# Two transformer layers: attention, attention experts, then 64 routed and shared experts

A Trainium2 kernel in Tile, and a series of changes to it. Each change is traced through the code, then its result is given.

The kernel keeps the four batches of `x` in SBUF and runs causal attention, four attention experts, a second attention layer, and a layer of 64 top-8 experts plus one shared expert. Work is written as Python generators whose yields decide how their instructions interleave; `run_attention` holds PE, DVE and Activation to code order through `manual_schedule(engines=IN_ORDER)`, and `layer1_ffn` holds PE alone. `route0` and `route1` rank the experts for each token and scatter rows to the DRAM tensors `xc` and `xs` with indirect DMAs on the GpSimd queue. In `layer1_ffn` the generators `shared`, `norm_last` and `experts` are advanced step by step in one loop, sharing PSUM pools of two slots (`ps3`) and four slots (`ps3m`). Dependencies between engines follow from the order in which the code emits accesses to a tile, and a slot goes back only after every access of its tile.

## The inputs

The reference program's inputs, by name, type and shape:

~~~text
L0_attn_x: float32 [4, 1024, 256]
L0_attn_w_attn: float32 [256, 768]
L0_attn_b_attn: float32 [768]
L0_attn_w_proj: float32 [256, 256]
L0_attn_b_proj: float32 [256]
L0_ffn_router_w: float32 [256, 4]
L0_ffn_router_b: float32 [4]
L0_ffn_wq: float32 [4, 256, 256]
L0_ffn_bq: float32 [4, 256]
L0_ffn_wk: float32 [4, 256, 256]
L0_ffn_bk: float32 [4, 256]
L0_ffn_wv: float32 [4, 256, 256]
L0_ffn_bv: float32 [4, 256]
L0_ffn_wo: float32 [4, 256, 256]
L0_ffn_bo: float32 [4, 256]
L1_attn_Wq: float32 [256, 256]
L1_attn_Wk: float32 [256, 256]
L1_attn_Wv: float32 [256, 256]
L1_attn_Wo: float32 [256, 256]
L1_ffn_gate_w: float32 [256, 64]
L1_ffn_shared_gate_w: float32 [256, 1]
L1_ffn_shared_gate_up_w: float32 [256, 1024]
L1_ffn_shared_down_w: float32 [512, 256]
L1_ffn_expert_gate_up_w: float32 [64, 256, 256]
L1_ffn_expert_down_w: float32 [64, 128, 256]
~~~

## The kernel

This version passes the check below. Parts that the changes do not touch are left out, as marked.

~~~python
from contextlib import ExitStack
import numpy as np
import concourse.bass as bass
import concourse.tile as tile
from concourse import mybir
from concourse.masks import make_identity
from concourse._compat import with_exitstack
F32 = mybir.dt.float32
BF16 = mybir.dt.bfloat16
U32 = mybir.dt.uint32
I32 = mybir.dt.int32
AF = mybir.ActivationFunctionType
ALU = mybir.AluOpType
AX = mybir.AxisListType
PSUM = bass.MemoryType.PSUM
DRAM = bass.MemoryType.DRAM
P = 128
B, T, C = 4, 1024, 256
H, HD = 16, 16
VW = HD + 1
NG = 4
NT = T // P
NTOK = B * T
E0 = 4
E1, TOPK, CAP = 64, 8, 128
I1, IS = 128, 512
EPS = 1e-5
NEG = -1.0e12
ROW_BIAS = 16
ROW_MAX = 17
GAP = 4
XW = C + E1 + 1
NROW = NTOK + CAP
NSLOT = E1 * CAP
IN_ORDER = {getattr(mybir.EngineType, e) for e in ("PE", "DVE", "Activation")}
class Kernel:
    def __init__(self, ctx, tc, ins, out):
        self.tc, self.nc, self.ins, self.out = tc, tc.nc, ins, out
        nc = self.nc
        self.const = ctx.enter_context(tc.tile_pool(name="const", bufs=1))
        self.xpool = ctx.enter_context(tc.tile_pool(name="x", bufs=1))
        self.npool = ctx.enter_context(tc.tile_pool(name="xnT", bufs=2))
        self.small = ctx.enter_context(tc.tile_pool(name="small", bufs=2))
# ... lines 44 to 46 left out
        for b in range(B):
            t = self.xpool.tile([P, NT, C], F32, tag=f"x{b}", name=f"x{b}")
            queue = nc.scalar if b else nc.sync
            queue.dma_start(out=t, in_=ins["x"][b].rearrange("(i p) c -> p i c", p=P))
            self.x.append(t)
        self.ident = self.const.tile([P, P], F32, tag="ident", name="ident")
        make_identity(nc, self.ident)
        self.z = self.const.tile([P, NTOK // P], F32, tag="z", name="z")
    def norm(self, b, ps, rows=None, pool=None):
        nc = self.nc
        x = self.x[b]
        mv = self.small.tile([P, NT, 2], F32, tag="mv", name="mv")
        for i in range(NT):
            st = self.small.tile([P, 6], F32, tag="st", name="st")
            nc.vector.bn_stats(st, x[:, i, :])
            nc.vector.bn_aggr(mv[:, i, :], st)
            if i == 3:
                yield
        rstd = self.small.tile([P, NT], F32, tag="rstd", name="rstd")
        nc.vector.tensor_scalar(rstd, mv[:, :, 1], EPS, None, ALU.add)
        yield
        nc.scalar.activation(rstd, rstd, AF.Sqrt)
        yield
        nc.vector.reciprocal(rstd, rstd)
        shift = self.small.tile([P, NT], F32, tag="shift", name="shift")
        nc.vector.scalar_tensor_tensor(shift, mv[:, :, 0], -1.0, rstd, ALU.mult, ALU.mult)
        xnT = (pool or self.npool).tile([P, 2, T], F32, tag="xnT", name="xnT")
        for h in range(2):
            if rows is None:
                part, here = self.new_rows(4), range(4)
            elif h == 0:
                part, here = rows, range(NT)
            else:
                here = ()
            for i in here:
                k = 4 * h + i
                nc.gpsimd.tensor_scalar(
                    part[:, i, 0:C], x[:, k, :], rstd[:, k : k + 1], shift[:, k : k + 1],
                    ALU.mult, ALU.add,
                )
            yield
# ... lines 88 to 90 left out
            pt = ps.tile([P, 2, 4, P], F32, tag="s", name="pt")
            for q in range(4):
                for c in range(2):
                    nc.tensor.transpose(
                        pt[:, c, q, :], part[:, (4 * h if rows is not None else 0) + q, c * P : (c + 1) * P],
                        self.ident,
                    )
# ... lines 98 to 101 left out
    def open_attention(self, ctx):
        tc, nc = self.tc, self.nc
        self.ps = ctx.enter_context(tc.tile_pool(name="ps", bufs=2, space=PSUM))
        self.ps_m = ctx.enter_context(tc.tile_pool(name="ps_m", bufs=3, space=PSUM))
        self.ps_av = ctx.enter_context(tc.tile_pool(name="ps_av", bufs=1, space=PSUM))
        self.qk = ctx.enter_context(tc.tile_pool(name="qk", bufs=3))
        self.pp = ctx.enter_context(tc.tile_pool(name="pp", bufs=6))
        self.p2 = ctx.enter_context(tc.tile_pool(name="p2", bufs=2))
        held = ctx.enter_context(tc.tile_pool(name="held", bufs=1))
        self.v_buf, self.mx_buf = [], []
        for k in range(2):
            v = held.tile([P, NT, H * VW + 32 - VW], F32, tag=f"v{k}", name=f"v{k}")
            nc.gpsimd.memset(v, 1.0)
            self.v_buf.append(v)
            m = held.tile([P, 4, 4, 32], F32, tag=f"mx{k}", name=f"mx{k}")
            nc.vector.memset(m, 0.0)
            self.mx_buf.append(m)
        self.n_v = self.n_mx = 0
        self.ident_b = held.tile([P, P], BF16, tag="ident_b", name="ident_b")
        nc.vector.tensor_copy(self.ident_b, self.ident)
        self.mask_kq = held.tile([P, P], BF16, tag="mask_kq", name="mask_kq")
        nc.gpsimd.memset(self.mask_kq, 0.0)
        nc.gpsimd.affine_select(
            self.mask_kq, self.mask_kq, pattern=[[1, P]], compare_op=ALU.is_ge, fill=NEG, base=0,
            channel_multiplier=-1,
        )
        self.mask = held.tile([P, P], F32, tag="mask", name="mask")
        nc.gpsimd.memset(self.mask, 0.0)
        nc.gpsimd.affine_select(
            self.mask, self.mask, pattern=[[-1, P]], compare_op=ALU.is_ge, fill=NEG, base=0,
            channel_multiplier=1,
        )
    def next_v(self):
        self.n_v += 1
        return self.v_buf[self.n_v % 2]
    def project(self, w, g, xnT, name, n=NT):
        nc = self.nc
        pt = self.ps.tile([P, 2, 512], F32, tag="s", name=name)
# ... lines 140 to 150 left out
    def project_v(self, w, xnT, v, n=NT):
        nc = self.nc
        for h in range((n + 3) // 4):
            m = min(4, n - 4 * h)
            pt = self.ps.tile([P, 4, C], F32, tag="s", name="pv")
# ... lines 156 to 170 left out
    def out_bias(self, pool, tag, bv, bo, wo):
        nc = self.nc
        col = self.p2.tile([P, 2], F32, tag="bcol", name="bcol")
        nc.sync.dma_start(out=col, in_=bv.rearrange("o (c p) -> p (o c)", p=P))
        rep = self.p2.tile([P, 2, P], F32, tag="brep", name="brep", bufs=1)
        nc.vector.tensor_copy(rep, col.unsqueeze(2).to_broadcast([P, 2, P]))
        row = self.p2.tile([P, C], F32, tag="brow", name="brow", bufs=1)
        nc.sync.dma_start(out=row, in_=bo.to_broadcast([P, C]))
        pb = self.ps_m.tile([P, 512], F32, tag="t", name="pbias")
        for c in range(2):
            nc.tensor.matmul(
                pb[:, 0:C], lhsT=rep[:, c, :], rhs=wo[:, c, :], start=(c == 0), stop=(c == 1)
            )
        out = pool.tile([P, C], F32, tag=tag, name="bias")
        nc.vector.tensor_tensor(out, pb[:, 0:C], row, ALU.add)
        return out
    def add_bias(self, b, bias):
        x = self.x[b]
        self.nc.gpsimd.tensor_tensor(x, x, bias.unsqueeze(1).to_broadcast([P, NT, C]), ALU.add)
# ... lines 190 to 209 left out
    def max_width(self, u, step, causal):
        q, half, _ = step
        k0, w = u["halves"][half]
        return u["q0"] + (q + 1) * P - k0 if causal and half == u["k"] else w
    def exp_from(self, u, kt, causal):
        return max(0, kt * P - u["q0"]) if causal else 0
    def next_max(self, u, b, causal):
        left = u["left"]
        if b is None:
            return left.pop(0)
        o, (kt, pair) = b
        width = o["nq"] * P - self.exp_from(o, kt, causal)
        best = min(
            left, key=lambda s: (s[2] == pair, abs(self.max_width(u, s, causal) - width))
        )
        left.remove(best)
        return best
    def both(self, a, b, causal):
        nc = self.nc
        masks, after = [], []
        if a is not None:
# ... lines 231 to 235 left out
            s = self.ps.tile([P, 2, 512], F32, tag="s", name="s1")
# ... lines 237 to 245 left out
            mx = u["mx"][:, q, 2 * pair : 2 * pair + 2, half]
            def maxima(s=s, w=w, diag=causal and half == u["k"]):
                if diag:
                    d = s[:, :, w - P : w]
                    nc.vector.tensor_tensor(
                        d, d, self.mask.unsqueeze(1).to_broadcast([P, 2, P]), ALU.add
                    )
                nc.vector.tensor_reduce(mx, s[:, :, 0:w], AX.X, ALU.max)
            after.append(maxima)
        if b is not None:
# ... lines 256 to 260 left out
            e = self.pp.tile([P, 2, 512], F32, tag="e", name="e")
            u["es"].setdefault(kt, {})[pair] = e, q0
            for jj in range(2):
                r = 32 * (2 * pair + jj)
                t = self.ps_m.tile([P, 512], F32, tag="t", name="s2")
# ... lines 266 to 287 left out
    def set_max(self, u):
# ... lines 289 to 297 left out
        pm = self.ps_m.tile([P, 512], F32, tag="t", name="pm")
# ... lines 299 to 305 left out
    def times_v(self, u, kt, half):
        nc = self.nc
        first = kt == u["kts"][0]
        if first and half == 0:
            u["av"] = self.ps_av.tile([P, 512], F32, tag="av", name="av")
# ... lines 311 to 328 left out
    def divide(self, u):
        nc = self.nc
        g, nq, i0 = u["g"], u["nq"], u["q0"] // P
        avs = self.p2.tile([P, 512], F32, tag="avs", name="avs")
        nc.scalar.copy(avs[:, 0 : nq * P], u["av"][:, 0 : nq * P])
        yield
        pt = self.ps_m.tile([P, 4, 4, 32], F32, tag="t", name="py")
# ... lines 336 to 339 left out
        rec = self.p2.tile([P, 4, 4], F32, tag="rec", name="rec")
# ... lines 341 to 350 left out
    def project_out(self, y, wo, give, n=NT):
        nc = self.nc
        yield
        for h in range((n + 3) // 4):
            m = min(4, n - 4 * h)
            pt = self.ps.tile([P, 4, 2, P], F32, tag="s", name="pyT")
            for q in range(m):
                for c in range(2):
                    nc.tensor.transpose(
                        pt[:, q, c, :], y[:, 4 * h + q, c * P : (c + 1) * P], self.ident
                    )
            yT = self.pp.tile([P, 4, 2, P], F32, tag="e", name="yT")
            nc.scalar.copy(yT[:, 0:m], pt[:, 0:m])
            yield
            po = self.ps.tile([P, 4, C], F32, tag="s", name="po")
            for q in range(m):
                for c in range(2):
                    nc.tensor.matmul(
                        po[:, q, :], lhsT=yT[:, q, c, :], rhs=wo[:, c, :],
                        start=(c == 0), stop=(c == 1),
                    )
            give(4 * h, m, po[:, 0:m])
            yield
    def add_to_x(self, b):
        def give(i, m, po):
            xs = self.x[b][:, i : i + m, :]
            self.nc.vector.tensor_tensor(xs, po, xs, ALU.add)
        return give
    def run_attention(self, jobs, causal):
        with self.tc.manual_schedule(engines=IN_ORDER):
            self._run_attention(jobs, causal)
    def _run_attention(self, jobs, causal):
# ... lines 383 to 394 left out
        def begin(name, u, parts, now=False):
            if now:
                next(parts)
            running.append(parts)
            u[name] = parts
        def settle(parts):
            for _ in parts:
                pass
            if parts in running:
                running.remove(parts)
        def prepare(u):
            if "needs" in u["job"]:
                settle(u["job"]["needs"])
            yield from u["job"]["prepare"](u["job"])
        def divide(u):
            parts = self.divide(u)
            next(parts)
            yield
            if "y" not in u["job"]:
                if ended:
                    settle(ended[-1])
                u["job"]["y"] = self.p2.tile([P, NT, C], F32, tag="y", name="y", bufs=1)
            yield from parts
        def make_qk(u):
            settle(next(o for o in units if o["job"] is u["job"])["prepare"])
            yield from u["job"]["make_qk"](u["job"], u["g"])
        def values(u):
            yield from u["job"]["values"](u["job"])
        def finish(u):
            for o in units:
                if o["job"] is u["job"]:
                    settle(o["divide"])
            yield from u["job"]["finish"](u["job"])
            if "then" in u["job"]:
                slow.append(u["job"]["then"])
# ... lines 430 to 445 left out
        for tick in range(len(ahead) + lead + 4):
# ... lines 447 to 452 left out
            if u is not None and "mx" not in u:
# ... lines 454 to 459 left out
                u["mx"] = self.p2.tile([P, 4, 4, 2], F32, tag="mx", name="mx")
# ... lines 461 to 491 left out
    def load_w(self, pool, name, src, width):
        t = pool.tile([P, 2, width], F32, tag=name, name=name)
        self.nc.sync.dma_start(out=t, in_=src.rearrange("(c p) n -> p c n", p=P))
        return t
    def load_row(self, pool, name, src):
        t = pool.tile([1, C], F32, tag=name, name=name)
        self.nc.sync.dma_start(out=t, in_=src)
        return t
    def layer0_attn(self):
# ... lines 501 to 506 left out
        bq = rp.tile([P, NG], F32, tag="a_bq", name="bq")
        bk = rp.tile([P, NG], F32, tag="a_bk", name="bk")
# ... lines 509 to 512 left out
        kc = self.p2.tile([P, T], F32, tag="kc", name="kc")
# ... lines 514 to 516 left out
        for b in range(B):
            def prepare(job, b=b):
                yield from self.norm(b, self.ps, self.new_rows())
                job["xnT"] = self.xnT_of[b]
                self.add_bias(b, bias)
            def values(job):
                job["v"] = self.next_v()
                yield from self.project_v(wv, job["xnT"], job["v"])
            def make_qk(job, g):
                qa = self.qk.tile([P, T], F32, tag="qa", name="qa")
                ka = self.qk.tile([P, T], F32, tag="ka", name="ka")
                job["qk", g] = qa, ka
                pq = self.project(wq, g, job["xnT"], "pq")
                nc.scalar.activation(
                    qa, pq, AF.Identity, bias=bq[:, g : g + 1], scale=0.25
                )
                yield
# ... lines 534 to 538 left out
            def finish(job, b=b):
                yield from self.project_out(job["y"], wo, self.add_to_x(b))
            jobs.append(dict(n=NT, prepare=prepare, make_qk=make_qk, values=values, finish=finish))
            jobs[b]["then"] = self.route0(b) if b else self.route_and_fill()
        self.run_attention(jobs, causal=True)
    def open_ffn(self, ctx):
        tc = self.tc
        self.r1 = ctx.enter_context(tc.tile_pool(name="r1", bufs=1))
        self.got = ctx.enter_context(tc.tile_pool(name="got", bufs=3))
        self.w1 = ctx.enter_context(tc.tile_pool(name="w1", bufs=2))
        dram = ctx.enter_context(tc.tile_pool(name="d1", bufs=1, space=DRAM))
        self.xc = [dram.tile([E0 * T, C], F32, tag=f"xc{b}", name=f"xc{b}") for b in range(B)]
        self.routed = {}
    def new_rows(self, n=NT):
        return self.rows.tile([P, n, C], F32, tag=f"rows{n}", name="rows")
    def ffn_constants(self):
        nc, ins, rp, fp = self.nc, self.ins, self.r1, self.f1
        self.rw = rp.tile([P, 2, E0], F32, tag="rw", name="rw")
        nc.sync.dma_start(out=self.rw, in_=ins["r_w"].rearrange("(c p) e -> p c e", p=P))
        self.rb = rp.tile([P, E0], F32, tag="rb", name="rb")
        nc.sync.dma_start(out=self.rb, in_=ins["r_b"].to_broadcast([P, E0]))
        self.tie = rp.tile([P, E0, E0], F32, tag="tie", name="tie")
        nc.gpsimd.memset(self.tie, 1.0)
# ... lines 562 to 565 left out
        self.f_bq = rp.tile([P, E0, NG], F32, tag="bq", name="bq")
        self.f_bk = rp.tile([P, E0, NG], F32, tag="bk", name="bk")
# ... lines 568 to 570 left out
        self.n_of = rp.tile([1, B, E0], F32, tag="n_of", name="n_of")
# ... lines 572 to 583 left out
        self.base = rp.tile([P, E0], F32, tag="base", name="base")
# ... lines 585 to 588 left out
        self.tiles = rp.tile([1, NT], F32, tag="tiles", name="tiles")
# ... lines 590 to 593 left out
        self.neg = rp.tile([P, 1], F32, tag="neg", name="neg")
        nc.sync.dma_start(out=self.neg, in_=ins["neg_rows"])
    def route0(self, b):
# ... lines 597 to 602 left out
        pl = self.ps_m.tile([P, 512], F32, tag="t", name="pl")
# ... lines 604 to 610 left out
        pr = sm.tile([P, NT, E0], F32, tag="pr", name="pr")
# ... lines 612 to 615 left out
        gt = sm.tile(square, F32, tag="gt", name="gt")
        nc.vector.tensor_tensor(gt, other, of, ALU.is_gt)
        eq = sm.tile(square, F32, tag="eq", name="eq")
# ... lines 619 to 621 left out
        rank = sm.tile([P, NT, E0], F32, tag="rank", name="rank")
        nc.vector.tensor_reduce(rank, gt, AX.X, ALU.add)
        mem = sm.tile([P, NT, E0], F32, tag="mem", name="mem")
        nc.vector.tensor_scalar(mem, rank, 1.5, None, ALU.is_lt)
        counts = sm.tile([P, NT + 1, E0], F32, tag="counts", name="counts")
# ... lines 627 to 632 left out
        pc = self.ps_m.tile([P, 512], F32, tag="t", name="pc")
# ... lines 634 to 645 left out
        cnt = rp.tile([P, E0], F32, tag=f"cnt{b}", name="cnt")
        nc.vector.tensor_copy(cnt, pc[:, nb : nb + E0])
        more = sm.tile([1, E0, NT], F32, tag="more", name="more")
# ... lines 649 to 653 left out
        at = sm.tile([P, NT, E0], F32, tag="at", name="at")
# ... lines 655 to 658 left out
        dest = rp.tile([P, NT, 2], U32, tag=f"dest{b}", name="dest")
        wt = rp.tile([P, NT, 2], F32, tag=f"wt{b}", name="wt")
        df = sm.tile([P, NT, 2], F32, tag="df", name="df")
        for k in range(2):
            for out, val in ((df, at), (wt, pr)):
                t = sm.tile([P, NT, E0], F32, tag="of_k", name="of_k")
                nc.vector.scalar_tensor_tensor(t, rank, float(k), val, ALU.is_equal, ALU.mult)
                nc.vector.tensor_reduce(out[:, :, k], t, AX.X, ALU.add)
        self.routed[b] = dict(cnt=cnt, dest=dest, wt=wt)
        yield
        sent = []
        for i in range(NT):
            for k in range(2):
                nc.vector.tensor_copy(dest[:, i, k : k + 1], df[:, i, k : k + 1])
                d = nc.gpsimd.indirect_dma_start(
                    out=self.xc[b][:, :],
                    out_offset=bass.IndirectOffsetOnAxis(ap=dest[:, i, k : k + 1], axis=0),
                    in_=rows[:, i, :], in_offset=None,
                )
                for o in sent:
                    self.tc.declare_no_dep(
                        d.ins, o.ins, reason="each token has its own places, and so its own rows"
                    )
                sent.append(d)
                yield
    def route_and_fill(self):
        yield from self.route0(0)
        nc, rows = self.nc, self.unfilled
        for e in range(0, E1, 4):
            nc.scalar.dma_start(
                out=self.xs[0][e * CAP : (e + 4) * CAP, :].rearrange("(e p) c -> p e c", p=P),
                in_=rows.unsqueeze(1).to_broadcast([P, 4, XW]),
            )
            yield
        zeros = rows[:, 0:C]
        for i in range(0, (B - 1) * NT, 6):
            nc.scalar.dma_start(
                out=self.sums[1][i * P : (i + 6) * P, :].rearrange("(i p) c -> p i c", p=P),
                in_=zeros.unsqueeze(1).to_broadcast([P, 6, C]),
            )
            yield
        for of, n in ((self.sums[0], (B - 1) * T), (self.sums[1], (B - 1) * T), (self.out, NTOK)):
            nc.scalar.dma_start(out=of[n:, :], in_=zeros)
        yield
    def softmax(self, out, logits, n):
        nc = self.nc
        m = self.small.tile([P, NT], F32, tag="sm_m", name="sm_m")
        nc.vector.tensor_reduce(m, logits, AX.X, ALU.max)
        nc.vector.tensor_tensor(out, logits, m.unsqueeze(2).to_broadcast([P, NT, n]), ALU.subtract)
        yield
        nc.scalar.activation(out, out, AF.Exp)
        yield
        nc.vector.tensor_reduce(m, out, AX.X, ALU.add)
        nc.vector.reciprocal(m, m)
        nc.vector.tensor_tensor(out, out, m.unsqueeze(2).to_broadcast([P, NT, n]), ALU.mult)
    def layer0_ffn(self):
        tc, nc, ins = self.tc, self.nc, self.ins
        nf = self.small.tile([1, E0], F32, tag="nf", name="nmax")
        nc.vector.tensor_reduce(nf, self.n_of.rearrange("o b e -> o e b"), AX.X, ALU.max)
        n_tiles = self.r1.tile([1, E0], I32, tag="n", name="n")
        nc.vector.tensor_copy(n_tiles, nf)
        def load(e):
            wp = self.w1
            return dict(
                q=self.load_w(wp, "wq", ins["f_wq"][e], 512),
                k=self.load_w(wp, "wk", ins["f_wk"][e], 512),
                v=self.load_w(wp, "wv", ins["f_wv"][e], C),
                o=self.load_w(wp, "wo", ins["f_wo"][e], C),
            )
        w = load(0)
        for e in range(E0):
            bias = self.out_bias(self.f1, f"bias{e}", ins["f_bv"][e], ins["f_bo"][e], w["o"])
            following = load(e + 1) if e + 1 < E0 else None
            count = nc.values_load(
                n_tiles[0:1, e : e + 1], min_val=0, max_val=NT,
                skip_runtime_bounds_check_because="a sum of NT comparisons",
            )
            for n in tc.Switch(count, NT + 1):
                jobs = [self.expert0(b, e, n, w, bias) for b in range(B)]
                if e == E0 - 1:
                    for b in range(B - 1):
                        jobs[b]["then"] = self.combine0(b)
                if n:
                    self.run_attention(jobs, causal=False)
                else:
                    for job in jobs:
                        for _ in job.get("then", ()):
                            pass
            w = following
    def expert0(self, b, e, n, w, bias):
        nc = self.nc
        cnt = self.routed[b]["cnt"]
        def prepare(job):
            rows = self.new_rows()
            nc.sync.dma_start(
                out=rows[:, 0:n],
                in_=self.xc[b][e * T : e * T + n * P, :].rearrange("(i p) c -> p i c", p=P),
            )
            kc = self.p2.tile([P, T], F32, tag="kc", name="kc")
# ... lines 758 to 767 left out
            xT = self.npool.tile([P, 2, T], F32, tag="xnT", name="xT")
            for h in range((n + 3) // 4):
                m = min(4, n - 4 * h)
                pt = self.ps.tile([P, 2, 4, P], F32, tag="s", name="pt")
# ... lines 772 to 782 left out
        def values(job):
            job["v"] = self.next_v()
            yield from self.project_v(w["v"], job["xnT"], job["v"], n)
        def make_qk(job, g):
            qa = self.qk.tile([P, T], F32, tag="qa", name="qa")
            ka = self.qk.tile([P, T], F32, tag="ka", name="ka")
# ... lines 789 to 800 left out
        def give(i, m, po):
            os = self.pp.tile([P, 4, C], F32, tag="e", name="os")
            nc.vector.tensor_tensor(
                os[:, 0:m], po, bias.unsqueeze(1).to_broadcast([P, m, C]), ALU.add
            )
            r0 = e * T + i * P
            nc.gpsimd.dma_start(
                out=self.xc[b][r0 : r0 + m * P, :].rearrange("(i p) c -> p i c", p=P), in_=os[:, 0:m]
            )
# ... lines 810 to 813 left out
    def combine0(self, b):
# ... lines 815 to 818 left out
        def add():
            i, g = got.pop(0)
            xs = self.x[b][:, i, :]
            for k in range(2):
                nc.vector.scalar_tensor_tensor(
                    xs, g[:, k, :], r["wt"][:, i, k : k + 1], xs, ALU.mult, ALU.add
                )
        for i in range(NT):
            g = self.got.tile([P, 2, C], F32, tag="g", name="g")
            for k in range(2):
                at = self.small.tile([P, 1], U32, tag="at_k", name="at_k", bufs=4)
# ... lines 830 to 842 left out
    def layer1_attn(self):
        tc, nc, ins = self.tc, self.nc, self.ins
        with tc.tile_pool(name="w2", bufs=1) as wp:
# ... lines 846 to 852 left out
            cos = wp.tile([P, T], F32, tag="cos", name="cos")
            sin = wp.tile([P, T], F32, tag="sin", name="sin")
            one = wp.tile([P, 1], F32, tag="one", name="one")
# ... lines 856 to 859 left out
            for b in range(B):
                def prepare(job, b=b):
                    yield from self.norm(b, self.ps)
                    job["xnT"] = self.xnT_of[b]
                def values(job):
                    job["v"] = self.next_v()
                    yield from self.project_v(wv, job["xnT"], job["v"])
                def make_qk(job, g):
                    xnT = job["xnT"]
                    qa = self.qk.tile([P, T], F32, tag="qa", name="qa")
                    ka = self.qk.tile([P, T], F32, tag="ka", name="ka")
                    job["qk", g] = qa, ka
                    for a, w, ws in ((qa, wq, wqs), (ka, wk, wks)):
                        t = self.p2.tile([P, T], F32, tag="kc", name="rot")
# ... lines 874 to 893 left out
    def open_moe(self, ctx):
        tc, nc, ins = self.tc, self.nc, self.ins
        wp = self.moe = ctx.enter_context(tc.tile_pool(name="m1", bufs=1))
        dram = ctx.enter_context(tc.tile_pool(name="dm", bufs=1, space=DRAM))
        self.xs = [
            dram.tile([NSLOT + n * T * TOPK, XW], F32, tag=f"xs{k}", name=f"xs{k}")
            for k, n in enumerate((B - 1, 1))
        ]
        self.sums = [
            dram.tile([(B - 1) * T + CAP, C], F32, tag=f"sum{k}", name=f"sum{k}") for k in range(2)
        ]
        self.xn_d = [dram.tile([P, 2, T], F32, tag=f"xn{b}", name=f"xn{b}") for b in range(B - 1)]
        self.gw = wp.tile([P, 2, E1 + 1], F32, tag="gw", name="gw")
# ... lines 907 to 912 left out
        self.before = wp.tile([P, P], F32, tag="before", name="before")
# ... lines 914 to 918 left out
        self.allones = wp.tile([P, P], F32, tag="allones", name="allones")
        nc.gpsimd.memset(self.allones, 1.0)
        self.first = wp.tile([P, E1], F32, tag="first", name="first")
# ... lines 922 to 925 left out
        self.full = wp.tile([1, 1], I32, tag="full", name="full")
        self.counts = wp.tile([P, NT + 1, E1], F32, tag="counts", name="counts")
        nc.vector.memset(self.counts[:, NT, :], 0.0)
    def temporary(self, name):
        return self.got.tile([P, 2, C], F32, tag="g", name=name).rearrange(
            "p k c -> p (k c)"
        ).rearrange("p (i e) -> p i e", e=E1)
    def empty(self, pool, spare):
        nc = self.nc
        empty = pool.tile([P, XW], F32, tag="empty", name="empty")
        nc.gpsimd.memset(empty, 0.0)
        nc.gpsimd.iota(
            empty[:, XW - 1 : XW], pattern=[[0, 1]], base=spare, channel_multiplier=1,
            allow_small_or_imprecise_dtypes=True,
        )
        return empty
    def half(self, of, b, h):
        r0 = b * T + h * 512
        return of[r0 : r0 + 512, :].rearrange("(q p) c -> p q c", p=P)
    def dispatch1(self, b):
# ... lines 946 to 948 left out
        rows = self.rows.tile([P, NT, XW], F32, tag="rowsx", name="rowsx")
# ... lines 950 to 953 left out
        if b == B - 2:
            self.sgu = self.xpool.tile([P, 2, 2 * IS], F32, tag="x0", name="sgu")
# ... lines 956 to 958 left out
            self.sdw = self.xpool.tile([P, IS // P, C], F32, tag="x1", name="sdw")
# ... lines 960 to 962 left out
            self.xn0 = self.xpool.tile([P, 2, T], F32, tag="x2", name="xn0")
            nc.sync.dma_start(out=self.xn0, in_=self.xn_d[0])
    def route1(self, b, rows, xnT, pm, temporary):
# ... lines 966 to 971 left out
        for h in range(2):
            pl = pm.tile([P, 512], F32, tag="t", name="pl")
            lg = pl[:, 0 : 4 * (E1 + 1)].rearrange("p (i e) -> p i e", e=E1 + 1)
            for q in range(4):
                i = 4 * h + q
                for c in range(2):
# ... lines 978 to 980 left out
                    )
            nc.vector.tensor_copy(pr[:, 4 * h : 4 * h + 4, :], lg[:, :, 0:E1])
            nc.vector.tensor_copy(self.z[:, b * NT + 4 * h : b * NT + 4 * h + 4], lg[:, :, E1])
            yield
        yield
        m = sm.tile([P, NT], F32, tag="sm_m", name="sm_m")
        wide = [P, NT, E1]
        nc.vector.tensor_reduce(m, pr, AX.X, ALU.max)
        nc.vector.tensor_tensor(pr, pr, m.unsqueeze(2).to_broadcast(wide), ALU.subtract)
        yield
        nc.scalar.activation(pr, pr, AF.Exp)
        yield
        yield
        nc.vector.tensor_reduce(m, pr, AX.X, ALU.add)
        nc.vector.reciprocal(m, m)
        nc.vector.tensor_tensor(pr, pr, m.unsqueeze(2).to_broadcast(wide), ALU.mult)
        yield
        mem = temporary("mem")
        v8 = sm.tile([P, NT, TOPK], F32, tag="v8", name="v8")
        for i in range(NT):
            nc.vector.max(v8[:, i, :], pr[:, i, :])
            nc.vector.match_replace(mem[:, i, :], v8[:, i, :], pr[:, i, :], -1.0)
            if i % 4 == 3:
# ... lines 1004 to 1009 left out
        total = sm.tile([P, NT], F32, tag="total", name="total")
        nc.vector.tensor_reduce(total, v8, AX.X, ALU.add)
        nc.vector.reciprocal(total, total)
        nc.vector.tensor_tensor(pr, pr, mem, ALU.mult)
        yield
        nc.vector.tensor_tensor(
            rows[:, :, C : C + E1], pr, total.unsqueeze(2).to_broadcast(wide), ALU.mult
        )
        yield
        yield
        pc = pm.tile([P, 512], F32, tag="t", name="pc")
# ... lines 1021 to 1026 left out
        )
        pce = pc.rearrange("p (i e) -> p i e", e=E1)
        nc.vector.scalar_tensor_tensor(mem, pce, float(CAP), mem, ALU.is_lt, ALU.mult)
        slot = temporary("slot")
        nc.vector.tensor_tensor(slot, pce, self.first.unsqueeze(1).to_broadcast(wide), ALU.add)
        nc.vector.tensor_tensor(slot, slot, mem, ALU.mult)
        yield
        last = b == B - 1
        none = sm.tile([P, NT, TOPK], F32, tag="none", name="none")
        nc.gpsimd.iota(
            none, pattern=[[P * TOPK, NT], [P, TOPK]],
            base=NSLOT + 1 + (0 if last else b * T * TOPK),
            channel_multiplier=1, allow_small_or_imprecise_dtypes=True,
        )
        s8 = sm.tile([P, NT, TOPK], F32, tag="s8", name="s8")
        for i in range(NT):
            nc.vector.max(s8[:, i, :], slot[:, i, :])
        lost = sm.tile([P, NT, TOPK], F32, tag="lost", name="lost")
        nc.vector.scalar_tensor_tensor(lost, s8, 0.5, none, ALU.is_lt, ALU.mult)
        nc.vector.tensor_tensor(lost, lost, s8, ALU.add)
        dest = sm.tile([P, NT, TOPK], U32, tag="dest", name="dest")
        yield
        if b == B - 2:
            pf = pm.tile([P, 512], F32, tag="t", name="pf")
            nc.tensor.matmul(
                pf[:, 0:E1], lhsT=self.allones, rhs=counts[:, NT, :], start=True, stop=True
            )
            least = sm.tile([P, 1], F32, tag="least", name="least")
            nc.vector.tensor_reduce(least, pf[:, 0:E1], AX.X, ALU.min)
            nc.vector.tensor_scalar(least, least, float(CAP), None, ALU.is_ge)
            nc.vector.tensor_copy(self.full, least[0:1, :])
        yield
        for i in range(NT):
            for k in range(TOPK):
                at = dest[:, i, k : k + 1]
                nc.vector.tensor_scalar(at, lost[:, i, k : k + 1], -1.0, None, ALU.add)
                d = nc.gpsimd.indirect_dma_start(
                    out=self.xs[int(last)][:, :],
                    out_offset=bass.IndirectOffsetOnAxis(ap=at, axis=0),
                    in_=rows[:, i, :], in_offset=None,
                )
                for o in self.sent:
                    self.tc.declare_no_dep(
                        d.ins, o.ins, reason="a slot is one token's; the rows behind are used once"
                    )
                self.sent.append(d)
                yield
    def shared_up(self, h, xnT, act):
        nc = self.nc
        xs = xnT[:, :, h * 512 : (h + 1) * 512]
        for f in range(IS // P):
            pgu = self.ps3.tile([P, 2, 512], F32, tag="s", name="pgu")
            for k in range(2):
                for c in range(2):
                    nc.tensor.matmul(
                        pgu[:, k, :],
                        lhsT=self.sgu[:, c, k * IS + f * P : k * IS + (f + 1) * P],
                        rhs=xs[:, c, :],
                        start=(c == 0),
                        stop=(c == 1),
                    )
            sl = self.p3.tile([P, 512], F32, tag="sl", name="sl")
            nc.scalar.activation(sl, pgu[:, 0, :], AF.Silu)
            nc.vector.tensor_tensor(act[:, f, :], sl, pgu[:, 1, :], ALU.mult)
            yield
    def shared_down(self, b, h, act, sig, to, add):
        nc = self.nc
        po = self.ps3.tile([P, 4, C], F32, tag="s", name="po3")
# ... lines 1095 to 1102 left out
        for q in range(4):
            k = b * NT + 4 * h + q
            nc.vector.scalar_tensor_tensor(
                to[:, q, :], po[:, q, :], sig[:, k : k + 1], add[:, q, :], ALU.mult, ALU.add
            )
        nc.sync.dma_start(out=self.half(self.out, b, h), in_=to)
        yield
    def layer1_ffn(self):
        tc, nc, ins, out = self.tc, self.nc, self.ins, self.out
        with ExitStack() as ctx:
            ps = self.ps3 = ctx.enter_context(tc.tile_pool(name="ps3", bufs=2, space=PSUM))
            pm = ctx.enter_context(tc.tile_pool(name="ps3m", bufs=4, space=PSUM))
            wp = ctx.enter_context(tc.tile_pool(name="w3", bufs=1))
            ep = ctx.enter_context(tc.tile_pool(name="e3", bufs=4))
            p2 = ctx.enter_context(tc.tile_pool(name="p3", bufs=4))
            self.p3 = ctx.enter_context(tc.tile_pool(name="p3s", bufs=2))
            p4 = ctx.enter_context(tc.tile_pool(name="p4", bufs=4))
            p8 = ctx.enter_context(tc.tile_pool(name="p8", bufs=6))
            xp = ctx.enter_context(tc.tile_pool(name="xnT3", bufs=2))
            rows = wp.tile([P, NT, XW], F32, tag="rowsx", name="rowsx")
            sig = wp.tile([P, NTOK // P], F32, tag="sig", name="sig")
            last = B - 1
            acts = ctx.enter_context(tc.tile_pool(name="acts", bufs=2 * (B - 1)))
            held = []
            def sum_tile():
                return p2.tile([P, 4, C], F32, tag="sum", name="sum")
            def shared():
                k = last * NT
                nc.scalar.activation(sig[:, 0:k], self.z[:, 0:k], AF.Sigmoid)
                xnT = self.xn0
                for b in range(B):
                    if b == last:
                        nc.scalar.activation(sig[:, k : k + NT], self.z[:, k : k + NT], AF.Sigmoid)
                        for h in range(2):
                            act = wp.tile([P, IS // P, 512], F32, tag="act", name="act")
                            yield from self.shared_up(h, self.xnT_of[b], act)
                            x = self.x[b][:, 4 * h : 4 * h + 4, :]
                            yield from self.shared_down(b, h, act, sig, sum_tile(), x)
                        continue
                    if b + 1 < last:
                        after = xp.tile([P, 2, T], F32, tag="xnT", name="xnT")
                        nc.sync.dma_start(out=after, in_=self.xn_d[b + 1])
                    for h in range(2):
                        act = acts.tile([P, IS // P, 512], F32, tag="act", name="act")
                        yield from self.shared_up(h, xnT, act)
                        held.append((b, h, act))
                    xnT = after
            def together():
                for b, h, act in held:
                    parts = [sum_tile() for _ in self.sums]
                    for part, of in zip(parts, self.sums):
                        nc.sync.dma_start(out=part, in_=self.half(of, b, h))
                    nc.gpsimd.tensor_tensor(parts[0], parts[0], parts[1], ALU.add)
                    yield from self.shared_down(b, h, act, sig, parts[1], parts[0])
            def norm_last():
# ... lines 1158 to 1160 left out
                pg = pm.tile([P, 512], F32, tag="t", name="pg")
# ... lines 1162 to 1169 left out
            def load_weights(e):
                gu = ep.tile([P, 2, 2 * I1], F32, tag="gu", name="gu")
                nc.sync.dma_start(out=gu, in_=ins["e_gu"][e].rearrange("(c p) f -> p c f", p=P))
                dn = ep.tile([P, C], F32, tag="dn", name="dn")
                nc.sync.dma_start(out=dn, in_=ins["e_dn"][e])
                weights[e] = gu, dn
            def load_tokens(e, xs):
                xg = ep.tile([P, XW], F32, tag="xg", name="xg")
                nc.sync.dma_start(out=xg, in_=xs[e * CAP : (e + 1) * CAP, :])
                tokens[e] = xg
            def expert(e, to):
                gu, dn = weights.pop(e)
                xg = tokens.pop(e)
                pt = pm.tile([P, 512], F32, tag="t", name="pt3")
# ... lines 1184 to 1187 left out
                xT = p4.tile([P, 2 * P], F32, tag="xT", name="xT")
                nc.scalar.copy(xT, pt[:, 0 : 2 * P])
                idx = p8.tile([P, 1], U32, tag="idx", name="idx")
                nc.vector.tensor_copy(idx, xg[:, XW - 1 : XW])
                yield
                ph = pm.tile([P, 512], F32, tag="t", name="ph")
# ... lines 1194 to 1198 left out
                sl = p4.tile([P, I1], F32, tag="sle", name="sle")
                nc.scalar.activation(sl, ph[:, 0:I1], AF.Silu)
                ac = p4.tile([P, I1], F32, tag="ace", name="ace")
                nc.vector.tensor_tensor(ac, sl, ph[:, I1 : 2 * I1], ALU.mult)
                yield
                pa = pm.tile([P, 512], F32, tag="t", name="pa3")
                nc.tensor.transpose(pa[:, 0:P], ac, self.ident)
                aT = p4.tile([P, P], F32, tag="aT", name="aT")
                nc.scalar.copy(aT, pa[:, 0:P])
                yield
                po = pm.tile([P, 512], F32, tag="t", name="poe")
                nc.tensor.matmul(po[:, 0:C], lhsT=aT, rhs=dn, start=True, stop=True)
                ye = p8.tile([P, C], F32, tag="ye", name="ye")
# ... lines 1212 to 1217 left out
                yield
            def experts(xs, to):
                live = []
                for e in range(3):
                    load_tokens(e, xs)
                    load_weights(e)
                for step in range(E1 + 3):
                    if step + 3 < E1:
                        load_tokens(step + 3, xs)
                        load_weights(step + 3)
                    if step < E1:
                        live.append(expert(step, to))
                    for parts in live:
                        next(parts)
# ... lines 1232 to 1235 left out
            with tc.manual_schedule(engines={mybir.EngineType.PE}):
                rest, normed, steps = shared(), norm_last(), experts(self.xs[0], self.sums)
                for k in range(4):
                    next(rest)
                for k, _ in enumerate(steps):
                    if k % 2 == 0:
# ... lines 1242 to 1251 left out
            for full in tc.Switch(flag, 2):
                if full:
                    continue
                with tc.manual_schedule(engines={mybir.EngineType.PE}):
                    nc.sync.dma_start(
                        out=self.xs[1][0:NSLOT, :].rearrange("(e p) c -> p e c", p=P),
                        in_=self.empty(wp, NTOK).unsqueeze(1).to_broadcast([P, E1, XW]),
                    )
                    def temporary(name):
                        return wp.tile([P, NT, E1], F32, tag=name, name=name)
# ... lines 1262 to 1267 left out
def tile_kernel(ctx, tc, ins, out):
    k = Kernel(ctx, tc, ins, out)
    k.open_moe(ctx)
    with ExitStack() as att:
        k.open_attention(att)
        k.open_ffn(att)
        with (
            tc.tile_pool(name="f1", bufs=1) as k.f1,
            tc.tile_pool(name="rows", bufs=2) as k.rows,
# ... lines 1277 to 1281 left out
def _strips(w):
    w = np.asarray(w)
    out = np.zeros((*w.shape[:-1], H, 32), w.dtype)
    out[..., :HD] = w.reshape(*w.shape[:-1], H, HD)
    return out.reshape(*w.shape[:-1], H * 32)
def _by_row(v, bias_row=None, max_row=0.0):
    v = v.reshape(H, 32).copy()
    if bias_row is not None:
        v[:, ROW_BIAS] = bias_row
    v[:, ROW_MAX] = max_row
    return np.ascontiguousarray(v.reshape(NG, P).T)
def _swapped(w):
    return w.reshape(w.shape[0], -1, 2)[:, :, ::-1].reshape(w.shape)
# ... lines 1295 to 1339 left out
def build(arrays):
    import concourse.bacc as bacc
    nc = bacc.Bacc("TRN2", target_bir_lowering=False, num_devices=1)
    ins = {
        k: nc.dram_tensor(f"in_{k}", a.shape, mybir.dt.from_np(a.dtype), kind="ExternalInput").ap()
        for k, a in arrays.items()
    }
    out = nc.dram_tensor("out_rows", (NROW, C), F32, kind="ExternalOutput").ap()
    with tile.TileContext(nc) as tc:
        tile_kernel(tc, ins, out)
    return nc
def kernel(**inputs):
    from concourse.bass_utils import run_bass_kernel_spmd as _run
    arrays = _layout(inputs)
    nc = build(arrays)
    r = _run(nc, [{f"in_{k}": a for k, a in arrays.items()}], core_ids=[0])
    return r.results[0]["out_rows"][:NTOK].reshape(B, T, C)
~~~

## The check

Each version is built for the chip and then run in the instruction-level simulator with its race detector on. The run must end, and the outputs must be finite and agree with the reference within bounds. A version can fail by a data race (a PSUM bank conflict among them), a semaphore race, a deadlock, NaN or inf, wrong values, a read of memory that it has not written, or a refusal by the build. The simulator fills memory that was never written with NaN and refuses most reads of bytes that still belong to an earlier tile. Tile gives a tile its slot at its first write; tiles of one tag take their slots in the order in which the code first writes them, while other ready work may be reordered; a deadlock over slots is found when the kernel is built.

## Change 1, to the kernel above

~~~diff
--- before.py
+++ after.py
@@ -9,6 +9,7 @@
 BF16 = mybir.dt.bfloat16
 U32 = mybir.dt.uint32
 I32 = mybir.dt.int32
+U16 = mybir.dt.uint16
 AF = mybir.ActivationFunctionType
 ALU = mybir.AluOpType
 AX = mybir.AxisListType
@@ -60,14 +61,9 @@
             st = self.small.tile([P, 6], F32, tag="st", name="st")
             nc.vector.bn_stats(st, x[:, i, :])
             nc.vector.bn_aggr(mv[:, i, :], st)
-            if i == 3:
-                yield
+            yield
         rstd = self.small.tile([P, NT], F32, tag="rstd", name="rstd")
-        nc.vector.tensor_scalar(rstd, mv[:, :, 1], EPS, None, ALU.add)
-        yield
-        nc.scalar.activation(rstd, rstd, AF.Sqrt)
-        yield
-        nc.vector.reciprocal(rstd, rstd)
+        yield from self.rsqrt(rstd, mv[:, :, 1])
         shift = self.small.tile([P, NT], F32, tag="shift", name="shift")
         nc.vector.scalar_tensor_tensor(shift, mv[:, :, 0], -1.0, rstd, ALU.mult, ALU.mult)
         xnT = (pool or self.npool).tile([P, 2, T], F32, tag="xnT", name="xnT")
@@ -99,6 +95,20 @@
                 xnT[:, :, h * 512 : (h + 1) * 512], pt.rearrange("p c q t -> p c (q t)")
             )
         self.xnT_of[b] = xnT
+    def rsqrt(self, y, var):
+        nc = self.nc
+        v = self.small.tile([P, NT], F32, tag="nr_v", name="nr_v")
+        nc.vector.tensor_scalar(v, var, EPS, None, ALU.add)
+        bits = y.bitcast(I32)
+        nc.vector.tensor_scalar(bits, v.bitcast(I32), 1, None, ALU.logical_shift_right)
+        nc.vector.tensor_scalar(bits, bits, -1.0, float(0x5F3759DF), ALU.mult, ALU.add)
+        nc.vector.tensor_scalar(v, v, -0.5, None, ALU.mult)
+        t = self.small.tile([P, NT], F32, tag="nr_t", name="nr_t")
+        for _ in range(3):
+            yield
+            nc.vector.tensor_tensor(t, y, y, ALU.mult)
+            nc.vector.tensor_tensor(t, t, v, ALU.mult)
+            nc.vector.scalar_tensor_tensor(y, t, 1.5, y, ALU.add, ALU.mult)
     def open_attention(self, ctx):
         tc, nc = self.tc, self.nc
         self.ps = ctx.enter_context(tc.tile_pool(name="ps", bufs=2, space=PSUM))
@@ -539,7 +549,7 @@
             def finish(job, b=b):
                 yield from self.project_out(job["y"], wo, self.add_to_x(b))
             jobs.append(dict(n=NT, prepare=prepare, make_qk=make_qk, values=values, finish=finish))
-            jobs[b]["then"] = self.route0(b) if b else self.route_and_fill()
+            jobs[b]["then"] = self.route0(b)
         self.run_attention(jobs, causal=True)
     def open_ffn(self, ctx):
         tc = self.tc
@@ -681,25 +691,6 @@
                     )
                 sent.append(d)
                 yield
-    def route_and_fill(self):
-        yield from self.route0(0)
-        nc, rows = self.nc, self.unfilled
-        for e in range(0, E1, 4):
-            nc.scalar.dma_start(
-                out=self.xs[0][e * CAP : (e + 4) * CAP, :].rearrange("(e p) c -> p e c", p=P),
-                in_=rows.unsqueeze(1).to_broadcast([P, 4, XW]),
-            )
-            yield
-        zeros = rows[:, 0:C]
-        for i in range(0, (B - 1) * NT, 6):
-            nc.scalar.dma_start(
-                out=self.sums[1][i * P : (i + 6) * P, :].rearrange("(i p) c -> p i c", p=P),
-                in_=zeros.unsqueeze(1).to_broadcast([P, 6, C]),
-            )
-            yield
-        for of, n in ((self.sums[0], (B - 1) * T), (self.sums[1], (B - 1) * T), (self.out, NTOK)):
-            nc.scalar.dma_start(out=of[n:, :], in_=zeros)
-        yield
     def softmax(self, out, logits, n):
         nc = self.nc
         m = self.small.tile([P, NT], F32, tag="sm_m", name="sm_m")
@@ -729,6 +720,18 @@
         for e in range(E0):
             bias = self.out_bias(self.f1, f"bias{e}", ins["f_bv"][e], ins["f_bo"][e], w["o"])
             following = load(e + 1) if e + 1 < E0 else None
+            if e == 0:
+                zeros = self.unfilled[:, 0:C]
+                nc.sync.dma_start(
+                    out=self.xs[0][0:NSLOT, :].rearrange("(e p) c -> p e c", p=P),
+                    in_=self.unfilled.unsqueeze(1).to_broadcast([P, E1, XW]),
+                )
+                nc.sync.dma_start(
+                    out=self.sums[1].rearrange("(i p) c -> p i c", p=P),
+                    in_=zeros.unsqueeze(1).to_broadcast([P, (B - 1) * NT + 1, C]),
+                )
+                nc.sync.dma_start(out=self.sums[0][(B - 1) * T :, :], in_=zeros)
+                nc.sync.dma_start(out=self.out[NTOK:NROW, :], in_=zeros)
             count = nc.values_load(
                 n_tiles[0:1, e : e + 1], min_val=0, max_val=NT,
                 skip_runtime_bounds_check_because="a sum of NT comparisons",
~~~

The change replaces `norm`'s `Sqrt` and reciprocal with a Newton-iteration `rsqrt`, adds yields there, and replaces `route_and_fill` with four sync-queue fills in `layer0_ffn` at `e == 0`. Two things are to be checked: whether the integer steps on `bits` give a seed from which three iterations converge, and whether the new fills cover the same rows of `xs[0]`, `sums` and `out` before their later users.

`tensor_scalar(v, var, EPS, None, ALU.add)` makes `v` at least 1e-5, and its bits shifted right by one lie below 2^30. The Trainium skill's DVE pages say that logical shifts act on raw bits, while `mult` and `add` run in fp32. So `float(0x5F3759DF)` rounds by 33, the shifted value by at most 32 and the sum by at most 64: under 130 units of 2^-23, about 1.6e-5 of a seed that is itself within 3.5 percent. With `v` scaled by -0.5, `(t + 1.5) * y` is Newton's step; an error e becomes about 1.5e², giving 0.0018, then 5e-6, then fp32 rounding. `norm` now has 13 printed yields, still below the 40 advances that `norm_last` has had when `shared` reaches `last`.

`xs[0][0:NSLOT, :]` is 64 × 128 = 8192 rows, what sixteen pieces of four experts covered. `sums[1]` has 3072 + 128 = 3200 rows, and `(B - 1) * NT + 1` = 25 blocks of 128 cover them. The other two fills write rows 3072 to 3199 of `sums[0]` and 4096 to 4223 of `out`. All four are emitted outside `tc.Switch`, ahead of layer 1, whose scatters name the whole of `self.xs[int(last)]` and so depend on the fill.

Verdict: it passes the check.

Result: the version passed the check.

## Change 2, on top of change 1

This one passes the check and is taken as given; later changes start from it.

~~~diff
--- before.py
+++ after.py
@@ -9,7 +9,6 @@
 BF16 = mybir.dt.bfloat16
 U32 = mybir.dt.uint32
 I32 = mybir.dt.int32
-U16 = mybir.dt.uint16
 AF = mybir.ActivationFunctionType
 ALU = mybir.AluOpType
 AX = mybir.AxisListType
@@ -61,9 +60,14 @@
             st = self.small.tile([P, 6], F32, tag="st", name="st")
             nc.vector.bn_stats(st, x[:, i, :])
             nc.vector.bn_aggr(mv[:, i, :], st)
-            yield
+            if i == 3:
+                yield
         rstd = self.small.tile([P, NT], F32, tag="rstd", name="rstd")
-        yield from self.rsqrt(rstd, mv[:, :, 1])
+        nc.vector.tensor_scalar(rstd, mv[:, :, 1], EPS, None, ALU.add)
+        yield
+        nc.scalar.activation(rstd, rstd, AF.Sqrt)
+        yield
+        nc.vector.reciprocal(rstd, rstd)
         shift = self.small.tile([P, NT], F32, tag="shift", name="shift")
         nc.vector.scalar_tensor_tensor(shift, mv[:, :, 0], -1.0, rstd, ALU.mult, ALU.mult)
         xnT = (pool or self.npool).tile([P, 2, T], F32, tag="xnT", name="xnT")
@@ -95,20 +99,6 @@
                 xnT[:, :, h * 512 : (h + 1) * 512], pt.rearrange("p c q t -> p c (q t)")
             )
         self.xnT_of[b] = xnT
-    def rsqrt(self, y, var):
-        nc = self.nc
-        v = self.small.tile([P, NT], F32, tag="nr_v", name="nr_v")
-        nc.vector.tensor_scalar(v, var, EPS, None, ALU.add)
-        bits = y.bitcast(I32)
-        nc.vector.tensor_scalar(bits, v.bitcast(I32), 1, None, ALU.logical_shift_right)
-        nc.vector.tensor_scalar(bits, bits, -1.0, float(0x5F3759DF), ALU.mult, ALU.add)
-        nc.vector.tensor_scalar(v, v, -0.5, None, ALU.mult)
-        t = self.small.tile([P, NT], F32, tag="nr_t", name="nr_t")
-        for _ in range(3):
-            yield
-            nc.vector.tensor_tensor(t, y, y, ALU.mult)
-            nc.vector.tensor_tensor(t, t, v, ALU.mult)
-            nc.vector.scalar_tensor_tensor(y, t, 1.5, y, ALU.add, ALU.mult)
     def open_attention(self, ctx):
         tc, nc = self.tc, self.nc
         self.ps = ctx.enter_context(tc.tile_pool(name="ps", bufs=2, space=PSUM))
@@ -1108,7 +1098,7 @@
             nc.vector.scalar_tensor_tensor(
                 to[:, q, :], po[:, q, :], sig[:, k : k + 1], add[:, q, :], ALU.mult, ALU.add
             )
-        nc.sync.dma_start(out=self.half(self.out, b, h), in_=to)
+        d = nc.sync.dma_start(out=self.half(self.out, b, h), in_=to)
         yield
     def layer1_ffn(self):
         tc, nc, ins, out = self.tc, self.nc, self.ins, self.out
@@ -1241,7 +1231,7 @@
                 for k in range(4):
                     next(rest)
                 for k, _ in enumerate(steps):
-                    if k % 2 == 0:
+                    if k % 2 == 0 or k < 24:
                         next(rest, None)
                     next(normed, None)
                 for _ in rest:
~~~

## Change 3, on top of change 2

~~~diff
--- before.py
+++ after.py
@@ -979,6 +979,7 @@
         m = sm.tile([P, NT], F32, tag="sm_m", name="sm_m")
         wide = [P, NT, E1]
         nc.vector.tensor_reduce(m, pr, AX.X, ALU.max)
+        yield
         nc.vector.tensor_tensor(pr, pr, m.unsqueeze(2).to_broadcast(wide), ALU.subtract)
         yield
         nc.scalar.activation(pr, pr, AF.Exp)
@@ -986,6 +987,7 @@
         yield
         nc.vector.tensor_reduce(m, pr, AX.X, ALU.add)
         nc.vector.reciprocal(m, m)
+        yield
         nc.vector.tensor_tensor(pr, pr, m.unsqueeze(2).to_broadcast(wide), ALU.mult)
         yield
         mem = temporary("mem")
@@ -993,13 +995,14 @@
         for i in range(NT):
             nc.vector.max(v8[:, i, :], pr[:, i, :])
             nc.vector.match_replace(mem[:, i, :], v8[:, i, :], pr[:, i, :], -1.0)
-            if i % 4 == 3:
+            if i % 2:
                 yield
         nc.vector.tensor_scalar(mem, mem, 0.0, None, ALU.is_lt)
         counts = self.counts
         nc.gpsimd.tensor_copy(counts[:, 0, :], counts[:, NT, :])
         for i in range(NT):
             nc.gpsimd.tensor_tensor(counts[:, i + 1, :], counts[:, i, :], mem[:, i, :], ALU.add)
+        yield
         total = sm.tile([P, NT], F32, tag="total", name="total")
         nc.vector.tensor_reduce(total, v8, AX.X, ALU.add)
         nc.vector.reciprocal(total, total)
@@ -1098,7 +1101,7 @@
             nc.vector.scalar_tensor_tensor(
                 to[:, q, :], po[:, q, :], sig[:, k : k + 1], add[:, q, :], ALU.mult, ALU.add
             )
-        d = nc.sync.dma_start(out=self.half(self.out, b, h), in_=to)
+        nc.sync.dma_start(out=self.half(self.out, b, h), in_=to)
         yield
     def layer1_ffn(self):
         tc, nc, ins, out = self.tc, self.nc, self.ins, self.out
@@ -1231,7 +1234,7 @@
                 for k in range(4):
                     next(rest)
                 for k, _ in enumerate(steps):
-                    if k % 2 == 0 or k < 24:
+                    if k % 2 == 0:
                         next(rest, None)
                     next(normed, None)
                 for _ in rest:
~~~

The change adds yields in `route1` around the softmax, the top-k loop and the `counts` chain, drops `d`, and advances `rest` only on even `k`. Two things are to be checked: whether `m`, `v8`, `pr` and `mem` keep their slots and contents across the added yields, and whether the PE order of `shared`, `norm_last` and `experts` lets every PSUM tile be freed.

`m` is drawn once per call of `route1`. The `subtract` reads the maximum before `tensor_reduce(m, pr, AX.X, ALU.add)` overwrites it, and the `mult` that ends the softmax reads the reciprocal; all are DVE instructions, emitted in that order on both sides of the new yields. `v8` and `mem` are filled at disjoint `i`, with four yields in the loop where there were two, and `is_lt` follows the whole loop. The GpSimd sums read `mem` ahead of the later write from `pce`, which depends on them. A slot goes back only after every access of its tile, so work emitted during a yield cannot take these bytes.

`pl` is copied out before the added yields begin, and `pc` is drawn after the last of them, so no added yield holds a PSUM slot. In `layer1_ffn`, `pgu` and `norm`'s `pt` are each written and read with no yield between, as are `pt3`, `ph` and `pa3`. PE alone is held to code order there. Advance 25 of `rest`, the first for `last`, falls at `k` = 40, after 40 advances of `norm_last`, against five printed yields in `norm`. This loop is that of the first kernel, which passes.

Verdict: it passes the check.

Result: the version passed the check.

## Change 4, on top of change 2

~~~diff
--- before.py
+++ after.py
@@ -1098,7 +1098,7 @@
             nc.vector.scalar_tensor_tensor(
                 to[:, q, :], po[:, q, :], sig[:, k : k + 1], add[:, q, :], ALU.mult, ALU.add
             )
-        d = nc.sync.dma_start(out=self.half(self.out, b, h), in_=to)
+        nc.sync.dma_start(out=self.half(self.out, b, h), in_=to)
         yield
     def layer1_ffn(self):
         tc, nc, ins, out = self.tc, self.nc, self.ins, self.out
@@ -1231,7 +1231,7 @@
                 for k in range(4):
                     next(rest)
                 for k, _ in enumerate(steps):
-                    if k % 2 == 0 or k < 24:
+                    if k % 2 == 0:
                         next(rest, None)
                     next(normed, None)
                 for _ in rest:
~~~

The change drops the unused name `d` in `shared_down` and advances `rest` only on even `k`, where it also advanced on every step below 24. Two things are to be checked: whether `shared` has appended every `act` to `held` before `together` reads it, and whether the resulting PE order of `shared`, `norm_last` and `experts` lets each `ps3` tile be freed.

`held.append((b, h, act))` follows each `shared_up` of batches 0 to 2, six appends in all. One `shared_up` yields four times, so the sixth append runs in advance 25 of `rest`. Four advances precede the loop and each even `k` adds one, which puts advance 25 at `k` = 40 of the 67 steps that `range(E1 + 3)` counts. The loop body holds only the two `next` calls, and `for _ in rest:` then runs `shared` to its end; none of these lines starts `together`. Its loop finds all six entries, and `acts` has `2 * (B - 1)` = 6 slots to keep them in.

`ps3` gives tag `s` two slots. A `pgu` is read by `Silu` and `mult` before the generator yields; `norm` copies `pt` directly after its transposes. Fewer advances therefore spread these groups further apart among the expert matmuls. For `last`, the single `act` slot of `wp` is freed by the first half's `shared_down`, which is earlier in PE order. `norm_last` has had 40 advances at `k` = 40, against five printed yields in `norm`. `norm` and this loop are again those of the first kernel, which passes.

Verdict: it passes the check.

Result: the version passed the check.

## Change 5, on top of change 2

~~~diff
--- before.py
+++ after.py
@@ -1098,7 +1098,7 @@
             nc.vector.scalar_tensor_tensor(
                 to[:, q, :], po[:, q, :], sig[:, k : k + 1], add[:, q, :], ALU.mult, ALU.add
             )
-        d = nc.sync.dma_start(out=self.half(self.out, b, h), in_=to)
+        nc.sync.dma_start(out=self.half(self.out, b, h), in_=to)
         yield
     def layer1_ffn(self):
         tc, nc, ins, out = self.tc, self.nc, self.ins, self.out
@@ -1123,7 +1123,7 @@
                 k = last * NT
                 nc.scalar.activation(sig[:, 0:k], self.z[:, 0:k], AF.Sigmoid)
                 xnT = self.xn0
-                for b in range(B):
+                for b in (0, last, *range(1, last)):
                     if b == last:
                         nc.scalar.activation(sig[:, k : k + NT], self.z[:, k : k + NT], AF.Sigmoid)
                         for h in range(2):
~~~

The change makes `shared` visit batch 0, then `last`, then the remaining batches, and drops the unused name `d` in `shared_down`. Two things are to be checked: whether the tile in `after`, loaded from `xn_d[1]`, stays valid until batch 1 uses it, and whether `norm_last` has set `xnT_of[last]` and the last columns of `self.z` by the step at which `shared` takes them.

For batch 0 the test `b + 1 < last` holds, so `after` is drawn from `xp`, loaded from `xn_d[1]`, and kept by `xnT = after`. The branch for `last` draws `act` from `wp` and a `sum` tile from `p2`, then leaves by `continue` without assigning either name. Batch 1 still reads the first tile, whose slot goes back only after that read.

`shared_up` yields four times per half, so batch 0 takes advances 1 to 8 and advance 9 enters the branch for `last`. Four advances precede the loop and each step below 24 adds one: advance 9 falls at `k` = 4, before that step's `next(normed, None)`. `norm_last` has had four advances, while `norm` has five printed yields before `self.xnT_of[b] = xnT`. No gate value of the last batch exists, and the three earlier batches wrote only columns 0 to 23 of `self.z`. The activation on `self.z[:, k : k + NT]`, with `k` = 24, is emitted ahead of any write to columns 24 to 31, so no dependency delays it and it reads unwritten bytes. `self.xnT_of[last]` is also stale, but its matmuls are emitted after this activation.

Verdict: it reads memory that it has not written, or goes out of bounds.

Result: the version read memory that it had not written, or went out of bounds.

~~~text
RuntimeError: Attempt to read data for sbuf tensor z_80 (id: 11) accessed memory that's uninitialized
~~~
